# A change to a kernel

A Trainium2 kernel in raw Bass. Each change is traced through the code before it is run; then its result is given, and at the end why.

## The inputs

From the reference program:

~~~python
kernel_name = 'mk_seq_preln_d1_jaxref_r4_84cfb2'
~~~

The reference program's inputs, by name, type and shape:

~~~text
L0_attn_x: float32 [16, 512, 256]
L0_attn_qkv_w: float32 [256, 768]
L0_attn_qkv_b: float32 [768]
L0_attn_proj_w: float32 [256, 256]
L0_attn_proj_b: float32 [256]
L0_attn_norm1_g: float32 [256]
L0_attn_norm1_b: float32 [256]
L0_attn_norm2_g: float32 [256]
L0_attn_norm2_b: float32 [256]
L0_attn_fc1_w: float32 [256, 1024]
L0_attn_fc1_b: float32 [1024]
L0_attn_fc2_w: float32 [1024, 256]
L0_attn_fc2_b: float32 [256]
L0_ffn_alpha: float32 []
L0_ffn_w_gate: float32 [256, 8]
L0_ffn_b_gate: float32 [8]
L0_ffn_W1m: float32 [256, 1024]
L0_ffn_b1m: float32 [1024]
L0_ffn_W2m: float32 [1024, 256]
L0_ffn_b2m: float32 [256]
L0_ffn_W1e: float32 [8, 256, 1024]
L0_ffn_b1e: float32 [8, 1024]
L0_ffn_W2e: float32 [8, 1024, 256]
L0_ffn_b2e: float32 [8, 256]
~~~

## The kernel

This version passes the check below. Parts that the changes do not touch are left out, as marked.

~~~python
from contextlib import ExitStack
import concourse.bass as bass
from concourse import mybir
P = 128
EPS = 1e-5
class Signal:
    def __init__(self, sem, per, unit=1):
        self.sem, self.per, self.unit = sem, per, unit
    def at(self, row, i=0):
        return (row * self.per + i + 1) * self.unit
    def all(self, row):
        return (row + 1) * self.per * self.unit
def build(nc, x, qkv_w, qkv_b, proj_w, proj_b, g1, b1, g2, b2, fc1_w, fc1_b, fc2_w, fc2_b,
# ... lines 14 to 16 left out
    ROWS, T, D = x.shape
    HID = fc1_w.shape[1]
    E = w_gate.shape[1]
    KD, KH, NT = D // P, HID // P, T // P
    HD, RAD = 16, 7
    HS = 4
    QB = P // HS
    NB = T // QB
    KW = 48
    G = 2
    GW = 64
# ... lines 28 to 30 left out
    LEFT = 8
    ZW = LEFT + T + 26
    NCH = 3 * KH
    HALF = 2
    NX = 2 * KH
    RING = 4
    SPLIT = 20
# ... lines 38 to 46 left out
    with ExitStack() as ctx:
        def sb(name, shape, dt=f32):
            return ctx.enter_context(nc.sbuf_tensor(name, shape, dt))
        def pair(name, shape):
            return [sb(f"{name}_hi", shape, f32r), sb(f"{name}_lo", shape, f32r)]
        def signal(name, per=1, unit=1):
            return Signal(ctx.enter_context(nc.semaphore(f"s_{name}")), per, unit)
# ... lines 54 to 65 left out
        acc = sb("acc", [P, NT, D])
# ... lines 67 to 82 left out
        ident = sb("ident", [P, P])
# ... lines 84 to 109 left out
        gates = sb("gates", [P, 2])
        b1x = sb("b1x", [P, 2, KH])
        b2x = tm[:, 0:2, :]
        b2sum = kT[:, LEFT:LEFT + D]
        psB = ctx.enter_context(nc.psum_tensor("psB", [P, 4, 512], f32))
        psA = ctx.enter_context(nc.psum_tensor("psA", [P, 4, 512], f32))
# ... lines 116 to 118 left out
        oG1 = oQK + 2 * KD
        oB1, oG2, oB2 = oG1 + KD, oG1 + 2 * KD, oG1 + 3 * KD
# ... lines 121 to 144 left out
        FIRST = 2 * KD
        NPC = len(pieces)
        def raw_piece(n):
            _, dst, inner = pieces[n]
# ... lines 149 to 153 left out
        def load_piece(eng, n):
            sem = praw[n % RING].sem
            if n == PROJ:
                for gr in range(G):
                    for s in range(HS):
                        first = (G * s + gr) * HD
                        eng.dma_start(raw_piece(n)[first:first + HD], pieces[n][0][gr, s]).then_inc(sem, 16)
            else:
                eng.dma_start(raw_piece(n), pieces[n][0]).then_inc(sem, 16)
        def loaded(n):
            return 16 * sum(G * HS if i == PROJ else 1 for i in range(n % RING, n + 1, RING))
        small_in, rows_in = signal("small_in", 8, 16), signal("rows_in", 8, 16)
        praw = [signal(f"praw{s}", 1, 16) for s in range(RING)]
        eraw = [signal(f"eraw{s}", 2 * NX // RING, 16) for s in range(RING)]
        x_first = [signal(f"x_first{i}", 1, 16) for i in range(NT)]
        xload, store = signal("xload", 1, 16), signal("store", 2, 16)
        consts, zeroed, dzero = signal("consts"), signal("zeroed", 2 + 2 * G), signal("dzero")
        small_ps, small_t = signal("small_ps"), signal("small_t")
        p_hi, p_lo, hbias_s, alpha_s = signal("p_hi"), signal("p_lo"), signal("hbias"), signal("alpha")
        up, gelu, h_hi, h_lo = signal("up"), signal("gelu"), signal("h_hi"), signal("h_lo")
# ... lines 174 to 179 stand in the diff
        vare_first, rstd_first = signal("vare_first", 2 * HALF), signal("rstd_first", 2 * HALF)
        vare, rstd = [signal(f"vare{n}", 2) for n in range(3)], [signal(f"rstd{n}", 1 if n == 0 else 2) for n in range(3)]
        tr1, t1_f0, t1_f1, t1_hi, t1_lo = signal("tr1", KD), signal("t1_f0"), signal("t1_f1"), signal("t1_hi", KD), signal("t1_lo", KD)
        qk, kT_s, qm_even, qm_odd = signal("qk", 4), signal("kT", KD), signal("qm_even", 8), signal("qm_odd", 8)
        val, vs_s, vb_in = signal("val", 2), signal("vs", 4), signal("vb_in", 12, 16)
        score, masked, smax_s, shifted = signal("score", 4), signal("masked", 8), signal("smax", 4), signal("shifted", 4)
        exped, ssum, rinv_s = signal("exped", 4), signal("ssum", 4), signal("rinv", 4)
        normed, trp, pT_s, av = signal("normed", 4), signal("trp", 8), signal("pT", 8), signal("av", 8)
        tA_hi, tA_lo, proj = signal("tA_hi", KD), signal("tA_lo", KD), signal("proj", 2)
        y_s, yb, x1 = signal("y", NT), signal("yb"), signal("x1", 2)
        tr2, t2_f0, t2_f1, t2_hi, t2_lo = signal("tr2", KD), signal("t2_f0"), signal("t2_f1"), signal("t2_hi", KD), signal("t2_lo", KD)
        sx_s, sxb, x2 = signal("sx"), signal("sxb"), signal("x2", 2)
        tr3, z3_hi, z3_lo = signal("tr3", KD), signal("z3_hi", KD), signal("z3_lo", KD)
        router, lg_s, m8_s, idx_s, tw_s, tanh_s = (signal(n) for n in ("router", "lg", "m8", "idx", "tw", "tanh"))
        gate_s, b1x_in, b2x_in, b2_s = signal("gate", 2), signal("b1x_in", 2, 16), signal("b2x_in", 2, 16), signal("b2", 2)
        def split_value(n):
            return n + 1
        def three(eng, dst, a, b, start, stop):
            for n, (u, v) in enumerate(((0, 0), (0, 1), (1, 0))):
                last = eng.matmul(dst, a[u], b[v], start=start and n == 0, stop=stop and n == 2)
            return last
# ... lines 201 to 205 left out
        def unit_scores(u):
            return pr[:, u % 2, :, :, 0:KW].rearrange("p b g k -> p (b g) k")
        HALVES = (range(0, NT // 2), range(NT // 2, NT))
        EXTRA = ((1.0, EPS), (1.0 + EPS, EPS * EPS))
        def values_bank(t, n):
            if n:
                return psA[:, 2, :] if t > 1 else psB[:, 1, :]
            return psA[:, 0 if t else 2, :]
        def proj_bank(t, h):
            return psA[:, 2 if h == 0 else 3 if t else 1, :]
        def turned_bank(t, h):
            return psA[0:PK, h, :] if t else psB[0:PK, 2 + h, :]
        def fc(t, m):
# ... lines 219 to 232 stand in the diff
                    eng.dma_start(dst.rearrange("p i n -> p (i n)"), src.rearrange("p i n -> p (i n)")).then_inc(vb_in.sem, 16)
        block = ctx.enter_context(nc.Block())
        @block.sync
        def _(sp):
            def weights(a, b):
                for n in range(a, b):
                    if n >= RING:
                        sp.wait_ge(p_lo.sem, split_value(n - RING))
                    load_piece(sp, n)
            for i in range(NT):
                sp.dma_start(xin[:, i, :], x[0, i * P:(i + 1) * P, :]).then_inc(x_first[i].sem, 16)
            rows = [(b1e.rearrange("e (c p) -> (e c) p", p=P), oE, E * KH), (b1m.rearrange("(c p) -> c p", p=P), oM, KH),
                    (fc1_b.rearrange("(c p) -> c p", p=P), oF, KH), (qkv_b.rearrange("(c p) -> c p", p=P)[0:2 * KD, :], oQK, 2 * KD),
                    (g1.rearrange("(c p) -> c p", p=P), oG1, KD), (b1.rearrange("(c p) -> c p", p=P), oB1, KD),
                    (g2.rearrange("(c p) -> c p", p=P), oG2, KD), (b2.rearrange("(c p) -> c p", p=P), oB2, KD)]
            for src, to, n in rows:
                sp.dma_start(small[to:to + n, :], src).then_inc(small_in.sem, 16)
# ... lines 250 to 252 left out
            for g in range(G):
                loads.append((bv[:, g * KD * GW:(g + 1) * KD * GW].rearrange("p (c n) -> p c n", c=KD),
                              qkv_b[2 * D:3 * D].rearrange("(o c g n) -> o c g n", o=1, c=KD, g=G)[:, :, g, :].to_broadcast([P, KD, GW])))
            loads += [(b2main[:, :], row(b2m).to_broadcast([P, D])), (wg[:, :, :], w_gate.rearrange("(k p) e -> p k e", p=P)),
                      (bg[:, :], row(b_gate).to_broadcast([P, E])), (al[:, 0:1], row(alpha).to_broadcast([P, 1]))]
            for dst, src in loads:
                sp.dma_start(dst, src).then_inc(rows_in.sem, 16)
            def chosen(f, ex):
                if f:
                    sp.wait_ge(gelu.sem, fc(f, NCH - 1) + 1)
                sp.wait_ge(tr3.sem, tr3.all(f))
                biases = smallT[:, oE:oE + E * KH].rearrange("p (e c) -> p e c", c=KH)
                for e in range(2):
                    sp.dma_start(b2x[:, e, :], b2e[bass.ds(ex[e], 1), :].to_broadcast([P, D])).then_inc(b2x_in.sem, 16)
# ... lines 267 to 273 stand in the diff
                if f >= 0:
                    sp.wait_ge(idx_s.sem, idx_s.at(f))
                    ex = [sp.value_load(idx[0:1, e:e + 1], min_val=0, max_val=E - 1) for e in range(2)]
                loads = 0
                for q, (kind, m) in enumerate(ORDER):
                    if kind == "f" and f >= 0:
                        while loads < NX and loads < m + RING + 1:
                            n, s, e, c = loads, loads % RING, loads // KH, loads % KH
                            if n == 0:
                                chosen(f, ex)
                            elif n == 1 and t < ROWS:
                                windows(sp, t)
                            if n >= RING:
                                sp.wait_ge(w_hi.sem, w_hi.at(f, n - RING))
                                sp.wait_ge(w_lo.sem, w_lo.at(f, n - RING))
                            elif f:
                                sp.wait_ge(w_hi.sem, w_hi.at(f - 1, NX - RING + n))
                                sp.wait_ge(w_lo.sem, w_lo.at(f - 1, NX - RING + n))
                            else:
                                sp.wait_ge(p_lo.sem, split_value(NPC - 1))
                            sp.dma_start(raw[:, s, 0:KD * P].rearrange("p (k n) -> p k n", k=KD),
                                         W1e[bass.ds(ex[e], 1), :, c * P:(c + 1) * P].rearrange("a (k p) n -> p (a k) n", p=P)
                                         ).then_inc(eraw[s].sem, 16)
                            sp.dma_start(raw[:, s, KD * P:],
                                         W2e[bass.ds(ex[e], 1), c * P:(c + 1) * P, :].rearrange("a p n -> p (a n)")
                                         ).then_inc(eraw[s].sem, 16)
                            loads += 1
                    if q == SPLIT and t + 1 < ROWS:
                        sp.wait_ge(sx_s.sem, sx_s.at(t))
                        sp.wait_ge(y_s.sem, y_s.all(t))
# ... lines 304 to 315 stand in the diff
            def const(ins):
                nonlocal made
                made += 1
                ins.then_inc(consts.sem, 1)
                g.wait_ge(consts.sem, made)
            const(g.memset(mhalf[:, :], -0.5))
            const(g.memset(one[:, :], 1.0))
            const(g.memset(ident[:, :], 0.0))
            const(g.affine_select(out=ident[:, :], in_=ident[:, :], compare_op=ALU.not_equal, fill=1.0, base=0,
                                  pattern=[[-1, P]], channel_multiplier=1))
            def power(row, n, adds, tiles=range(NT)):
                lo, w = tiles[0], len(tiles)
                half = 1 if tiles[-1] == NT - 1 else 0
                to = (0, 2 * NT, 3 * NT)[n] + lo
                g.wait_ge(mv_s[n].sem, mv_s[n].at(row, tiles[-1]))
# ... lines 331 to 345 left out
                elif n == 1:
                    g.wait_ge(z1_s.sem, z1_s.all(row))
# ... lines 348 to 351 left out
                g.tensor_tensor(rs[:, to:to + ww], ve[:, lo:lo + ww], mhalf[:, 0:ww], ALU.pow).then_inc(rstd[n].sem, 1)
            def roots(j, a_, b_):
                for h in range(HALF):
                    lo, hi = HALVES[h][0], HALVES[h][-1] + 1
                    g.wait_ge(mv_s[0].sem, mv_s[0].at(0, hi - 1))
                    n = (1 - j) * HALF + h
                    g.tensor_scalar(ve[:, j * NT + lo:j * NT + hi], mv[:, 0, lo:hi, 1], a_, b_, ALU.mult, ALU.add).then_inc(vare_first.sem, 1)
                    g.wait_ge(vare_first.sem, vare_first.at(0, n))
                    g.tensor_tensor(rs[:, j * NT + lo:j * NT + hi], ve[:, j * NT + lo:j * NT + hi], mhalf[:, 0:hi - lo], ALU.pow).then_inc(rstd_first.sem, 1)
            g.memset(vs[:, :, :, :].rearrange("p g i n -> p (g i n)"), 0.0).then_inc(zeroed.sem, 1)
            roots(1, *EXTRA[1])
# ... lines 363 to 365 left out
                const(g.affine_select(out=v, in_=v, compare_op=ALU.is_ge, fill=0.0, base=0, pattern=[[-HD, HS]], channel_multiplier=1))
                const(g.affine_select(out=v, in_=v, compare_op=ALU.is_ge, fill=0.0, base=HD - 1, pattern=[[HD, HS]], channel_multiplier=-1))
            const(g.memset(band[:, :], 0.0))
            for h in range(HS):
                v = band[QB * h:QB * h + QB, :]
# ... lines 371 to 377 stand in the diff
                for n in range(a, b):
                    dst = pieces[n][1]
                    g.wait_ge(p_hi.sem, split_value(n))
                    g.wait_ge(p_lo.sem, split_value(n - 1))
                    g.tensor_tensor(dst[1], raw_piece(n), dst[0].bitcast(f32), ALU.subtract).then_inc(p_lo.sem, 1)
            def split(t, n):
                f, s = t - 1, n % RING
                g.wait_ge(eraw[s].sem, eraw[s].at(f, 2 * (n // RING) + 1))
                if n >= RING:
                    g.wait_ge(down.sem, fc(t, KH + n - RING) + 1)
                elif f:
                    g.wait_ge(down.sem, fc(t - 1, NCH - RING + n) + 1)
                g.tensor_scalar(wx[0][:, s, :], raw[:, s, :], 1.0, 0.0, ALU.mult, ALU.add).then_inc(w_hi.sem, 1)
                g.wait_ge(w_hi.sem, w_hi.at(f, n))
                g.tensor_tensor(wx[1][:, s, :], raw[:, s, :], wx[0][:, s, :].bitcast(f32), ALU.subtract).then_inc(w_lo.sem, 1)
            def norm1_bias(t):
                g.wait_ge(y_s.sem, y_s.all(t))
                g.tensor_tensor(y[:, :, :], y[:, :, :], bproj[:, :].unsqueeze(1).to_broadcast([P, NT, D]), ALU.add).then_inc(yb.sem, 1)
            def shortcut(t):
                g.wait_ge(x1.sem, x1.all(t))
                g.wait_ge(t2_lo.sem, t2_lo.all(t))
                if t > 0:
                    g.wait_ge(acc_s.sem, acc_s.at(t - 1, 1))
                g.tensor_tensor(sx[:, :, :], xin[:, :, :], y[:, :, :], ALU.add).then_inc(sx_s.sem, 1)
                g.wait_ge(sx_s.sem, sx_s.at(t))
# ... lines 403 to 409 stand in the diff
                first, n = GW * gr, 2 + 2 * gr
                g.memset(vb[first:first + LEFT, 0, 0, :], 0.0).then_inc(zeroed.sem, 1)
# ... lines 412 to 417 stand in the diff
                    if t > 0 and q < NQ and ORDER[q][0] == "f" and 3 <= ORDER[q][1] < 3 + RING:
                        split(t, ORDER[q][1] - 3)
                    if t > 0 and q >= 2 and ORDER[q - 2][0] == "f" and KH <= ORDER[q - 2][1] < NCH - RING:
                        split(t, ORDER[q - 2][1] - KH + RING)
                    if t == ROWS:
                        continue
# ... lines 424 to 450 stand in the diff
            for z in zT:
                zeros += [z[:, :, 0:LEFT].bitcast(f32), z[:, :, LEFT + T:ZW].bitcast(f32)]
            for z in zeros:
                v.memset(z, 0.0).then_inc(dzero.sem, 1)
# ... lines 455 to 459 left out
            for i in range(NT):
                if i % 2 == 0:
                    v.wait_ge(rstd_first.sem, rstd_first.at(0, i * HALF // NT))
                v.tensor_scalar(tn[:, i, :], xin[:, i, :], mv[:, 0, i, 0:1], rs[:, NT + i:NT + i + 1], ALU.subtract, ALU.mult).then_inc(z1_s.sem, 1)
            def weights_low(lo, hi):
                for n in range(lo, hi):
# ... lines 466 to 472 stand in the diff
                for i in tiles:
                    if n == 1 and row:
                        v.wait_ge(mv_s[2].sem, mv_s[2].at(row - 1, i))
                    elif n == 0:
# ... lines 477 to 480 left out
                for i in tiles:
# ... lines 482 to 485 left out
            def h_low(t, kind, m, q):
                c = fc(t, m) if kind == "f" else mc(t, m)
                v.wait_ge(h_hi.sem, c + 1)
                v.tensor_tensor(hr[1][:, c % 2, :], hf[:, c % 3, :], hr[0][:, c % 2, :].bitcast(f32), ALU.subtract).then_inc(h_lo.sem, 1)
# ... lines 490 to 503 stand in the diff
                        v.wait_ge(x2.sem, x2.at(f, h))
                        if f:
                            v.wait_ge(store.sem, store.at(f - 1, h))
                    sl, old = (a[:, 2 * h:2 * h + 2, :].rearrange("p i n -> p (i n)") for a in (acc, acc if part else sx))
                    v.scalar_tensor_tensor(sl, psB[:, 2 + h, :], gates[:, part - 1:part] if part else al[:, 1:2], old, ALU.mult, ALU.add).then_inc(acc_s.sem, 1)
# ... lines 509 to 519 stand in the diff
                v.wait_ge(hi.sem, hi.at(t, c))
                v.tensor_tensor(dst[1][:, c, off:off + T], psA[:, bank, :], dst[0][:, c, off:off + T].bitcast(f32), ALU.subtract).then_inc(lo.sem, 1)
            def query_blocks(t, u):
                c, th = divmod(u, 2)
                v.wait_ge(qk.sem, qk.at(t, 2 * c + 1 if c or t else 0))
# ... lines 525 to 528 left out
                src = psA[:, 3 if c or t == 0 else 1, th * UB * QB:(th + 1) * UB * QB].rearrange("p (b q) -> p b q", q=QB)
                for s in range(HS):
                    v.tensor_scalar(qm[:, th, :, s * QB:(s + 1) * QB], src, smallT[:, oQK + c:oQK + c + 1], hmask[:, s:s + 1],
                                    ALU.add, ALU.mult).then_inc(qm_even.sem, 1)
            def values(t, n):
                v.wait_ge(val.sem, val.at(t, n))
                if t == 0 and n == 0:
                    v.wait_ge(zeroed.sem, 1)
                if t:
                    v.wait_ge(vb_in.sem, vb_in.all(t - 1))
                bank = values_bank(t, n)
                for g in range(G):
                    dst = vs[:, g, 2 * n:2 * n + 2, :].rearrange("p i (h e d) -> p i h e d", e=G, d=HD)[:, :, :, g, :]
                    src = bank.rearrange("p (i g n) -> p i g n", i=2, g=G)[:, :, g, :].rearrange("p i (h d) -> p i h d", d=HD)
                    bias = bv[:, g * KD * GW:(g + 1) * KD * GW].rearrange("p (h d) -> p h d", d=HD).unsqueeze(1).to_broadcast([P, 2, KD * HS, HD])
                    v.tensor_tensor(dst, src, bias, ALU.add).then_inc(vs_s.sem, 1)
            def mask(t, u):
                for h in range(2):
                    v.wait_ge(score.sem, score.at(t, u))
                    if u >= 2:
                        v.wait_ge(trp.sem, trp.at(t, 2 * (u - 2) + 1))
                    elif t:
                        v.wait_ge(trp.sem, trp.at(t - 1, 2 * (u + 2) + 1))
                    if u == 0:
                        v.wait_ge(tr1.sem, tr1.all(t))
                    v.scalar_tensor_tensor(
                        pr[:, u % 2, :, h, 0:KW], psA[:, h, 0:UB * KW].rearrange("p (b k) -> p b k", k=KW), HD ** -0.5,
                        band[:, :].unsqueeze(1).to_broadcast([P, UB, KW]), ALU.mult, ALU.add).then_inc(masked.sem, 1)
            def shift(t, u):
# ... lines 558 to 561 left out
                v.tensor_tensor(s, s, smax[:, th, :].unsqueeze(2).to_broadcast([P, UB * G, KW]), ALU.subtract).then_inc(shifted.sem, 1)
            def normalise(t, u):
                th, s = u % 2, unit_scores(u)
                v.wait_ge(exped.sem, exped.at(t, u))
                v.tensor_reduce(smax[:, th, :], s, AX.X, ALU.add).then_inc(ssum.sem, 1)
# ... lines 567 to 569 left out
                v.tensor_tensor(s, s, rinv[:, th, :].unsqueeze(2).to_broadcast([P, UB * G, KW]), ALU.mult).then_inc(normed.sem, 1)
            def attended_low(t, c):
                plain_low(t, c, 2 + c, tA_hi, tA_lo, zT, LEFT)
            def norm2_stats(t):
                for h in range(2):
                    sl = y[:, 2 * h:2 * h + 2, :].rearrange("p i n -> p (i n)")
                    v.wait_ge(proj.sem, proj.at(t, h))
                    v.wait_ge(yb.sem, yb.at(t))
                    v.tensor_tensor(sl, sl, proj_bank(t, h), ALU.add).then_inc(x1.sem, 1)
                    v.wait_ge(x1.sem, x1.at(t, h))
                    stats(t, 1, y, HALVES[h])
            def norm2_apply(t, h):
                v.wait_ge(rstd[1].sem, rstd[1].at(t, h))
                for i in HALVES[h]:
                    v.tensor_scalar(tm[:, i, :], y[:, i, :], mv[:, 1, i, 0:1], rs[:, 2 * NT + i:2 * NT + i + 1], ALU.subtract, ALU.mult).then_inc(z_s.sem, 1)
            def norm3_stats(t):
                for h in range(2):
                    sl = sx[:, 2 * h:2 * h + 2, :].rearrange("p i n -> p (i n)")
                    v.wait_ge((down if h else down_1).sem, mc(t, KH - 1) + 1)
                    v.wait_ge(sxb.sem, sxb.at(t))
                    v.tensor_tensor(sl, sl, psA[:, 2 + h, :], ALU.add).then_inc(x2.sem, 1)
                    v.wait_ge(x2.sem, x2.at(t, h))
                    stats(t, 2, sx, HALVES[h])
            def norm3_apply(t):
                v.wait_ge(tr2.sem, tr2.all(t))
                for i in range(NT):
                    if i % 2 == 0:
                        v.wait_ge(rstd[2].sem, rstd[2].at(t, i * 2 // NT))
                    v.tensor_scalar(tm[:, i, :], sx[:, i, :], mv[:, 2, i, 0:1], rs[:, 3 * NT + i:3 * NT + i + 1], ALU.subtract, ALU.mult).then_inc(z_s.sem, 1)
# ... lines 599 to 601 left out
            def shifts(row):
                v.wait_ge(*((rstd[0].sem, rstd[0].at(row - 1)) if row else (rstd_first.sem, rstd_first.all(0))))
                if row:
                    v.wait_ge(y_s.sem, y_s.all(row - 1))
                v.scalar_tensor_tensor(nb[:, :], mv[:, 0, :, 0], -1.0, rs[:, 0:NT], ALU.mult, ALU.mult).then_inc(nb_s.sem, 1)
            def norm1_z(row):
                v.wait_ge(rstd[0].sem, rstd[0].at(row - 1))
                v.wait_ge(trp.sem, trp.all(row - 1))
                for i in range(NT):
                    v.tensor_scalar(tn[:, i, :], xin[:, i, :], mv[:, 0, i, 0:1], rs[:, NT + i:NT + i + 1], ALU.subtract, ALU.mult).then_inc(z1_s.sem, 1)
            def choose(t):
                v.wait_ge(router.sem, router.at(t))
                v.scalar_tensor_tensor(lg[:, :], (psA[:, 1, 0:E] if t else psB[:, 2, 0:E]), 1.0 / T, bg[:, :], ALU.mult, ALU.add).then_inc(lg_s.sem, 1)
# ... lines 615 to 621 left out
            def route_gates(f):
                v.wait_ge(tanh_s.sem, tanh_s.at(f))
                if f:
                    v.wait_ge(acc_s.sem, acc_s.all(f - 1))
                for k in range(2):
                    v.tensor_scalar(gates[:, k:k + 1], tw[:, 1:2], al[:, 2 + k:3 + k], al[:, 2:3], ALU.mult, ALU.add).then_inc(gate_s.sem, 1)
            def route_bias(f):
# ... lines 629 to 631 left out
                    v.wait_ge(score.sem, score.all(f + 1))
                v.scalar_tensor_tensor(b2sum, b2x[:, 0, :], gates[:, 0:1], b2main[:, :], ALU.mult, ALU.add).then_inc(b2_s.sem, 1)
                v.wait_ge(b2_s.sem, b2_s.at(f, 0))
                v.scalar_tensor_tensor(b2sum, b2x[:, 1, :], gates[:, 1:2], b2sum, ALU.mult, ALU.add).then_inc(b2_s.sem, 1)
            def add_bias(f):
# ... lines 637 to 643 stand in the diff
            for c in range(KD):
                v.tensor_scalar(hbias[:, c, :], hmask[:, :], smallT[:, oQK + c:oQK + c + 1], None, ALU.mult).then_inc(hbias_s.sem, 1)
# ... lines 646 to 652 stand in the diff
                for k in range(2):
                    v.tensor_scalar(al[:, 2 + k:3 + k], al[:, 1:2], k - 0.5, 0.5 - k, ALU.mult, ALU.add).then_inc(alpha_s.sem, 1)
                v.tensor_scalar(b2main[:, :], b2main[:, :], al[:, 1:2], None, ALU.mult).then_inc(alpha_s.sem, 1)
                v.wait_ge(alpha_s.sem, 4)
            for t in range(ROWS + 1):
                f = t - 1
                for q in range(NQ + 2):
                    if q >= 2 and there(ORDER[q - 2][0], t) and ORDER[q - 2][0] == "f" and ORDER[q - 2][1] % KH == KH - 1:
                        gather(t, ORDER[q - 2][1])
                    if t < ROWS:
                        if q == 3:
                            normalise(t, 0)
                        elif q == 9:
# ... lines 666 to 678 stand in the diff
                            if t > 1:
                                values(t, 1)
# ... lines 681 to 688 stand in the diff
                        else:
                            normalise(t, 1)
                    elif q == 4 and t > 0 and t < ROWS:
                        normalise(t, 1)
                    elif q == 5 and t < ROWS:
                        mask(t, 2)
                        shift(t, 2)
                    elif q == 7 and t < ROWS:
                        mask(t, 3)
# ... lines 698 to 738 left out
        def _(a):
# ... lines 740 to 752 left out
            def hidden(t, kind, m):
                c = fc(t, m) if kind == "f" else mc(t, m)
                if kind == "m":
                    src, func, bias = psA[:, m % 2, :], ACT.Gelu, smallT[:, oF + m:oF + m + 1]
                else:
                    src, func = psB[:, m % 2, :], ACT.Gelu_apprx_tanh
                    bias = smallT[:, oM + m:oM + m + 1] if m < KH else b1x[:, (m - KH) // KH, m % KH:m % KH + 1]
# ... lines 760 to 764 left out
                a.activation(hf[:, c % 3, :], src, func, bias=bias).then_inc(gelu.sem, 1)
                a.wait_ge(gelu.sem, c + 1)
                if c >= 2:
                    a.wait_ge(down.sem, c - 1)
                a.activation(hr[0][:, c % 2, :], hf[:, c % 3, :], ACT.Copy).then_inc(h_hi.sem, 1)
            def gained_T(t, tr, f0, f1, hi, bank, gain, bias):
                a.wait_ge(tr.sem, tr.at(t, 0))
                a.activation(zf[0], psA[:, bank, :], ACT.Identity, bias=smallT[:, bias:bias + 1], scale=smallT[:, gain:gain + 1]).then_inc(f0.sem, 1)
                for c in range(KD):
                    a.wait_ge((f1 if c else f0).sem, (f1 if c else f0).at(t))
                    a.activation(zT[0][:, c, LEFT:LEFT + T], zf[c], ACT.Copy).then_inc(hi.sem, 1)
            def keys(t, c):
# ... lines 777 to 784 left out
                a.activation(kT[:, LEFT:LEFT + T], psA[:, 2 if c else 0, :], ACT.Identity, bias=smallT[:, oQK + j:oQK + j + 1]).then_inc(kT_s.sem, 1)
# ... lines 786 to 796 left out
            def norm1_y(t):
# ... lines 798 to 800 left out
                for i in range(NT):
                    a.activation(y[:, i, :], xin[:, i, :], ACT.Identity, bias=nb[:, i:i + 1], scale=rs[:, i:i + 1]).then_inc(y_s.sem, 1)
# ... lines 803 to 813 left out
            def turned(t, u):
                for h in range(2):
# ... lines 816 to 818 left out
                    else:
                        a.wait_ge(t1_lo.sem, t1_lo.all(t))
                    a.activation(pT[0:PK, 4 * h:4 * h + 4, :].rearrange("p b q -> p (b q)"), turned_bank(t, h), ACT.Copy).then_inc(pT_s.sem, 1)
            def attended_high(t, c):
# ... lines 823 to 825 left out
                    a.wait_ge(val.sem, val.all(t))
                a.activation(zT[0][:, c, LEFT:LEFT + T], psA[:, 2 + c, :], ACT.Copy).then_inc(tA_hi.sem, 1)
            gained_T(0, tr1, t1_f0, t1_f1, t1_hi, 0, oG1, oB1)
            weights_high(FIRST - 1, FIRST)
            keys(0, 0)
# ... lines 831 to 836 stand in the diff
                    if q < NQ and there(ORDER[q][0], t):
                        hidden(t, *ORDER[q])
                    if q == 0 and f >= 0:
                        a.wait_ge(tw_s.sem, tw_s.at(f))
                        a.activation(tw[:, 1:2], tw[:, 0:1], ACT.Tanh, scale=0.5).then_inc(tanh_s.sem, 1)
                    if t == ROWS:
                        continue
# ... lines 844 to 888 left out
                    elif q == SPLIT + 8 and t + 1 < ROWS:
                        a.wait_ge(t2_lo.sem, t2_lo.all(t))
                        a.wait_ge(up.sem, mc(t, KH - 1) + 1)
# ... lines 892 to 901 left out
                    elif q == NQ:
                        if t:
                            a.wait_ge(up.sem, fc(t, NCH - 1) + 1)
                            a.wait_ge(router.sem, router.at(t - 1))
                        for c in range(KD):
                            a.wait_ge(tr3.sem, tr3.at(t, c))
                            a.activation(z3[0][:, c, :], psA[:, 2 + c, :], ACT.Identity, accum_out=msum[:, c:c + 1]).then_inc(z3_hi.sem, 1)
# ... lines 909 to 911 left out
        def _(pe):
            def transposes(tr, c, src, bank):
                for i in range(NT):
                    last = pe.transpose(psA[:, bank, i * P:(i + 1) * P], src[:, i, c * P:(c + 1) * P], ident[:, :])
                last.then_inc(tr.sem, 1)
            def chunk_up(t, kind, m):
                if kind == "m":
                    ps, z, off = psA, zT, LEFT
# ... lines 920 to 922 left out
                else:
                    ps, z, off = psB, z3, 0
                    w1, _ = chunk_weights(m)
                    if m == 0:
                        pe.wait_ge(z3_lo.sem, z3_lo.all(t - 1))
                    if m >= KH:
                        pe.wait_ge(w_lo.sem, w_lo.at(t - 1, m - KH))
                    if m >= 2:
                        pe.wait_ge(gelu.sem, fc(t, m - 2) + 1)
                    elif t > 1:
                        pe.wait_ge(gelu.sem, fc(t - 1, NCH - 2 + m) + 1)
                    elif m == 1:
                        pe.wait_ge(vs_s.sem, vs_s.all(1))
                for k in range(KD):
                    if kind == "m" and m == 0:
                        pe.wait_ge(t2_lo.sem, t2_lo.at(t, k))
                    last = three(pe, ps[:, m % 2, :], w1[k], [a[:, k, off:off + T] for a in z], k == 0, k == KD - 1)
                last.then_inc(up.sem, 1)
            def chunk_down(t, kind, m):
                if kind == "m":
                    c, ps, w2, j = mc(t, m), psA, [w[:, m, :] for w in wf2], m
                    if t == 0 and m % 2 == 0:
                        pe.wait_ge(p_lo.sem, split_value(SECOND + m // 2))
                else:
                    c, ps, w2, j = fc(t, m), psB, chunk_weights(m)[1], m % KH
                    if t == 1 and m < KH and m % 2 == 0:
                        pe.wait_ge(p_lo.sem, split_value(NPC - KH // 2 + m // 2))
                def tokens(i):
                    a = [h[:, c % 2, i * P:(i + 1) * P] for h in hr]
                    return three(pe, ps[:, 2 + i // 2, (i % 2) * D:(i % 2 + 1) * D], a, w2, j == 0 and i % 2 == 0, j == KH - 1 and i % 2 == 1)
                pe.wait_ge(h_lo.sem, c + 1)
                for h in range(2):
                    if j == 0 and kind == "m":
                        pe.wait_ge(x1.sem, x1.at(t, h))
                    elif j == 0 and m:
                        pe.wait_ge(acc_s.sem, acc_s.at(t - 1, 2 * (m // KH - 1) + h))
                    elif j == 0 and t > 1:
# ... lines 960 to 966 stand in the diff
                for k in range(KD):
                    if c == 0:
                        pe.wait_ge(t1_lo.sem, t1_lo.at(t, k))
                    last = three(pe, psA[:, bank, :], [w[:, k, col:col + P] for w in wqkv], [z[:, k, LEFT:LEFT + T] for z in zT], k == 0, k == KD - 1)
                last.then_inc(qk.sem, 1)
            def values(t, n, parts=range(2)):
                bank = values_bank(t, n)
                for j in parts:
                    to = LEFT + (2 * n + j) * P
                    for k in range(KD):
                        last = three(pe, bank[:, j * D:(j + 1) * D].rearrange("p (g c n) -> p g c n", g=G, c=KD), [z[:, k, to:to + P] for z in zT],
                                     [w[:, k, 2 * D:].rearrange("p (c g n) -> p g c n", c=KD, g=G) for w in wqkv], k == 0, k == KD - 1)
# ... lines 979 to 1034 left out
            def project(t, parts):
                for h in range(2):
                    for j in range(2):
                        i = 2 * h + j
                        for k in parts:
                            last = three(pe, proj_bank(t, h)[:, j * D:(j + 1) * D], [z[:, k, LEFT + i * P:LEFT + (i + 1) * P] for z in zT],
# ... lines 1041 to 1043 left out
            def route(t):
                pe.wait_ge(z3_hi.sem, z3_hi.all(t))
                for k in range(KD):
                    last = pe.matmul(psA[:, 1, 0:E] if t else psB[:, 2, 0:E], msum[:, k:k + 1].to_broadcast([P, P]), wg[:, k, :], start=k == 0, stop=k == KD - 1)
                last.then_inc(router.sem, 1)
            def next_norm(row):
                pe.wait_ge(z1_s.sem, z1_s.all(row))
                for c in range(KD):
                    pe.wait_ge(gelu.sem, mc(row - 1, KH - 2 + c) + 1)
                    transposes(tr1, c, tn, c)
# ... lines 1054 to 1061 stand in the diff
                    for i in HALVES[h]:
                        last = pe.transpose(psA[:, c, i * P:(i + 1) * P], tn[:, i, c * P:(c + 1) * P], ident[:, :])
                    if h:
                        last.then_inc(tr1.sem, 1)
# ... lines 1066 to 1072 stand in the diff
            pe.wait_ge(p_lo.sem, split_value(3))
            project_qk(0, 0, 1, 0)
            pe.wait_ge(rows_in.sem, rows_in.all(0))
            values(0, 0)
            for t in range(ROWS + 1):
                f = t - 1
                for q in range(NQ + 2):
                    if q < NQ and there(ORDER[q][0], t):
                        chunk_up(t, *ORDER[q])
                    if q == SPLIT + 8 and t == 0:
# ... lines 1083 to 1165 left out
                    elif q == NQ + 1:
# ... lines 1167 to 1170 left out
                        elif t:
                            pe.wait_ge(gelu.sem, mc(t, KH - 1) + 1)
# ... lines 1173 to 1197 left out
~~~

## The check

Each version is built for the chip and then run in the instruction-level simulator with its race detector on. The run must end, and the outputs must be finite and agree with the reference within bounds. A version can fail by a data race, a semaphore race, a deadlock, NaN or inf, wrong values, a read of memory that it has not written, or a refusal by the build. The simulator fills memory that was never written with NaN and refuses most reads of bytes that still belong to an earlier tile.

## Change 1, to the kernel above

~~~diff
--- before.py
+++ after.py
@@ -174,6 +174,7 @@
         down_1, down = signal("down_1"), signal("down")
         w_hi, w_lo = signal("w_hi", NX), signal("w_lo", NX)
         acc_s, acc_b = signal("acc", 6), signal("acc_b")
+        last_b, last_down, last_acc, last_store = signal("last_b", 2), signal("last_down"), signal("last_acc"), signal("last_store", 1, 16)
         nb_s = signal("nb")
         z1_s, z_s = signal("z1", NT), signal("z", 2 * NT)
         st_s, mv_s = [signal(f"st{n}", NT) for n in range(3)], [signal(f"mv{n}", NT) for n in range(3)]
@@ -219,14 +220,14 @@
             return CHUNK["f", t - 1, m]
         def mc(t, m):
             return CHUNK["m", t, m]
-        def windows(eng, t):
+        WINDOWS = ((0, 0, P - LEFT, LEFT, range(1, NT), 1), (0, LEFT, 0, KW - LEFT, range(NT), 0),
+                   (1, 0, QB - LEFT, KW, range(NT), 0), (2, 0, 2 * QB - LEFT, KW, range(NT), 0),
+                   (3, 0, 3 * QB - LEFT, QB + LEFT, range(NT), 0), (3, QB + LEFT, 0, KW - QB - LEFT, range(0, NT - 1), -1))
+        def windows(eng, t, some=WINDOWS):
             eng.wait_ge(vs_s.sem, vs_s.all(t))
             if t:
                 eng.wait_ge(av.sem, av.all(t - 1))
-            for s, key, at, n, tiles, back in (
-                    (0, 0, P - LEFT, LEFT, range(1, NT), 1), (0, LEFT, 0, KW - LEFT, range(NT), 0),
-                    (1, 0, QB - LEFT, KW, range(NT), 0), (2, 0, 2 * QB - LEFT, KW, range(NT), 0),
-                    (3, 0, 3 * QB - LEFT, QB + LEFT, range(NT), 0), (3, QB + LEFT, 0, KW - QB - LEFT, range(0, NT - 1), -1)):
+            for s, key, at, n, tiles, back in some:
                 for gr in range(G):
                     dst = vb[GW * gr + key:GW * gr + key + n, s, tiles[0]:tiles[-1] + 1, :]
                     src = vs[at:at + n, gr, tiles[0] - back:tiles[-1] + 1 - back, :]
@@ -267,7 +268,7 @@
                     sp.dma_start(b1x[:, e, :], biases[:, bass.ds(ex[e], 1), :].rearrange("p a c -> p (a c)")).then_inc(b1x_in.sem, 16)
             weights(FIRST, 2 * RING)
             sp.wait_ge(zeroed.sem, zeroed.all(0))
-            windows(sp, 0)
+            windows(sp, 0, WINDOWS[:4])
             weights(2 * RING, 17)
             for t in range(ROWS + 1):
                 f = t - 1
@@ -304,12 +305,22 @@
                         sp.dma_start(xin[:, :, :], x[t + 1, :, :].rearrange("(i p) n -> p i n", p=P)).then_inc(xload.sem, 16)
                         if t == 0:
                             weights(17, NPC)
-                if f >= 0:
+                if t == ROWS:
+                    def tokens(a, b):
+                        return out[f, a * P:b * P, :].rearrange("(i p) n -> p i n", p=P)
+                    sp.wait_ge(acc_s.sem, acc_s.at(f, 4))
+                    sp.dma_start(tokens(0, 2), acc[:, 0:2, :]).then_inc(store.sem, 16)
+                    sp.wait_ge(last_acc.sem, last_acc.at(0))
+                    sp.dma_start(tokens(2, 3), acc[:, 2:3, :]).then_inc(last_store.sem, 16)
+                    sp.wait_ge(acc_s.sem, acc_s.at(f, 5))
+                    sp.dma_start(tokens(3, 4), acc[:, 3:4, :]).then_inc(store.sem, 16)
+                elif f >= 0:
                     for h in range(2):
                         sp.wait_ge(acc_s.sem, acc_s.at(f, 4 + h))
                         sp.dma_start(out[f, h * T // 2:(h + 1) * T // 2, :].rearrange("(i p) n -> p i n", p=P),
                                      acc[:, 2 * h:2 * h + 2, :]).then_inc(store.sem, 16)
             sp.wait_ge(store.sem, store.all(ROWS - 1))
+            sp.wait_ge(last_store.sem, last_store.at(0))
         @block.gpsimd
         def _(g):
             made = 0
@@ -371,7 +382,6 @@
                 const(g.affine_select(out=v, in_=v, compare_op=ALU.is_ge, fill=-1e30, base=RAD - LEFT, pattern=[[1, KW]], channel_multiplier=-1))
                 const(g.affine_select(out=v, in_=v, compare_op=ALU.is_ge, fill=-1e30, base=LEFT + RAD, pattern=[[-1, KW]], channel_multiplier=1))
             assert made == N_CONST, made
-            roots(0, *EXTRA[0])
             g.wait_ge(dzero.sem, 7)
             g.wait_ge(rows_in.sem, rows_in.all(0))
             def weights(a, b):
@@ -403,7 +413,7 @@
                 if t == 0:
                     g.wait_ge(h_lo.sem, mc(0, 0) + 1)
                 g.tensor_tensor(sx[:, :, :], sx[:, :, :], bfc2[:, :].unsqueeze(1).to_broadcast([P, NT, D]), ALU.add).then_inc(sxb.sem, 1)
-            g.wait_ge(rstd_first.sem, rstd_first.all(0))
+            g.wait_ge(rstd_first.sem, rstd_first.at(0, HALF - 1))
             g.memset(vb[HP:GW, :, :, :].rearrange("p s i n -> p (s i n)"), 0.0).then_inc(zeroed.sem, 1)
             g.wait_ge(zeroed.sem, 2)
             for gr in range(G):
@@ -412,6 +422,7 @@
                 g.wait_ge(zeroed.sem, n + 1)
                 g.memset(vb[first:first + KW, HS - 1, NT - 1, :], 0.0).then_inc(zeroed.sem, 1)
                 g.wait_ge(zeroed.sem, n + 2)
+            roots(0, *EXTRA[0])
             weights(4, 8)
             for t in range(ROWS + 1):
                 for q in range(NQ + 2):
@@ -424,27 +435,28 @@
                     if q == 2 and t == 0:
                         g.wait_ge(normed.sem, normed.at(0, 3))
                         norm1_bias(0)
-                        weights(8, 13)
+                        weights(8, 12)
                     elif q == 7 and t:
                         norm1_bias(t)
                     elif q == 14:
                         for h in range(2):
                             power(t, 1, EXTRA[:1], HALVES[h])
+                        if t == 0:
+                            weights(12, 13)
                     elif q == SPLIT - 1:
                         shortcut(t)
                         if t == 0:
                             weights(13, 17)
                     elif q == SPLIT + 4 and t + 1 < ROWS:
+                        if t == 0:
+                            weights(17, 18)
                         power(t + 1, 0, EXTRA)
-                    elif q == SPLIT + 5 and t == 0:
-                        g.wait_ge(z1_s.sem, z1_s.all(1))
-                        weights(17, 19)
                     elif q == SPLIT + 9:
                         for h in range(2):
                             power(t, 2, EXTRA[:1], HALVES[h])
                     elif q == NQ and t == 0:
                         g.wait_ge(z_s.sem, z_s.all(0))
-                        weights(19, NPC)
+                        weights(18, NPC)
         @block.vector
         def _(v):
             zeros = [kT[:, 0:LEFT], kT[:, LEFT + T:ZW], pr[:, 1, :, :, KW:].rearrange("p b g k -> p (b g) k")]
@@ -466,7 +478,7 @@
                     dst = pieces[n][1]
                     v.wait_ge(p_hi.sem, split_value(n))
                     v.tensor_tensor(dst[1], raw_piece(n), dst[0].bitcast(f32), ALU.subtract).then_inc(p_lo.sem, 1)
-            weights_low(0, FIRST - 1)
+            weights_low(0, FIRST - 2)
             v.wait_ge(small_ps.sem, 1)
             v.tensor_copy(smallT[:, :], psA[:, 3, 0:NSM]).then_inc(small_t.sem, 1)
             def stats(row, n, src, tiles=range(NT)):
@@ -490,14 +502,25 @@
             def gather(t, m):
                 f, part = t - 1, m // KH
                 for h in range(2):
+                    if h and t == ROWS and part == 2:
+                        v.wait_ge(acc_s.sem, acc_s.at(f, 3))
+                        for i, sem in ((2, last_down), (3, down)):
+                            v.wait_ge(sem.sem, sem.at(0) if i == 2 else fc(t, m) + 1)
+                            v.scalar_tensor_tensor(acc[:, i, :], psB[:, 3, (i - 2) * D:(i - 1) * D], gates[:, 1:2], acc[:, i, :], ALU.mult, ALU.add
+                                                   ).then_inc((last_acc if i == 2 else acc_s).sem, 1)
+                        continue
                     if h:
                         v.wait_ge(down.sem, fc(t, m) + 1)
                     else:
                         v.wait_ge(down_1.sem, fc(t, m) + 1)
                     if part == 1 and h == 0:
                         v.wait_ge(gate_s.sem, gate_s.all(f))
-                    if part == 2:
+                    if part == 1 and t == ROWS:
+                        v.wait_ge(last_b.sem, last_b.at(0, h))
+                    elif part == 2 and t < ROWS:
                         v.wait_ge(acc_b.sem, acc_b.at(f))
+                    elif part == 2:
+                        v.wait_ge(acc_s.sem, acc_s.at(f, 2 + h))
                     elif part:
                         v.wait_ge(acc_s.sem, acc_s.at(f, h))
                     else:
@@ -509,11 +532,13 @@
             def gained_low(hi, lo, c, gained):
                 v.wait_ge(hi.sem, hi.at(gained, c))
                 v.tensor_tensor(zT[1][:, c, LEFT:LEFT + T], zf[c], zT[0][:, c, LEFT:LEFT + T].bitcast(f32), ALU.subtract).then_inc(lo.sem, 1)
-            def gained_T(t, tr, f1, hi, lo, bank, gain, bias):
+            def gained_second(t, tr, f1, bank, gain, bias):
                 v.wait_ge(tr.sem, tr.at(t, 1))
                 if t == 0:
                     v.wait_ge(small_t.sem, 1)
                 v.tensor_scalar(zf[1], psA[:, bank, :], smallT[:, gain + 1:gain + 2], smallT[:, bias + 1:bias + 2], ALU.mult, ALU.add).then_inc(f1.sem, 1)
+            def gained_T(t, tr, f1, hi, lo, bank, gain, bias):
+                gained_second(t, tr, f1, bank, gain, bias)
                 for c in range(KD):
                     gained_low(hi, lo, c, t)
             def plain_low(t, c, bank, hi, lo, dst, off):
@@ -637,7 +662,15 @@
                 v.wait_ge(b2_s.sem, b2_s.all(f))
                 v.wait_ge(acc_s.sem, acc_s.at(f, 3))
                 v.tensor_tensor(acc[:, :, :], acc[:, :, :], b2sum.unsqueeze(1).to_broadcast([P, NT, D]), ALU.add).then_inc(acc_b.sem, 1)
-            gained_T(0, tr1, t1_f1, t1_hi, t1_lo, 1, oG1, oB1)
+            def add_bias_half(f, h):
+                sl = acc[:, 2 * h:2 * h + 2, :]
+                v.wait_ge(b2_s.sem, b2_s.all(f))
+                v.wait_ge(acc_s.sem, acc_s.at(f, h))
+                v.tensor_tensor(sl, sl, b2sum.unsqueeze(1).to_broadcast([P, 2, D]), ALU.add).then_inc(last_b.sem, 1)
+            gained_second(0, tr1, t1_f1, 1, oG1, oB1)
+            weights_low(FIRST - 2, FIRST - 1)
+            for c in range(KD):
+                gained_low(t1_hi, t1_lo, c, 0)
             weights_low(FIRST - 1, FIRST)
             v.wait_ge(consts.sem, N_CONST)
             v.wait_ge(small_t.sem, 1)
@@ -646,7 +679,6 @@
             query_blocks(0, 0)
             v.wait_ge(rows_in.sem, rows_in.all(0))
             values(0, 0)
-            shifts(0)
             def alphas():
                 v.tensor_scalar(al[:, 1:2], al[:, 0:1], 0.1, 1.0, ALU.max, ALU.min).then_inc(alpha_s.sem, 1)
                 v.wait_ge(alpha_s.sem, 1)
@@ -666,13 +698,16 @@
                             normalise(t, 3)
                         elif q == 15:
                             norm2_apply(t, 1)
+                    if q == 0 and t == 1:
+                        mask(t, 0)
                     if q < NQ and there(ORDER[q][0], t):
                         h_low(t, *ORDER[q], q)
                     if q == 0:
                         if f >= 0:
                             route_gates(f)
                         if t < ROWS:
-                            mask(t, 0)
+                            if t != 1:
+                                mask(t, 0)
                             if t == 0:
                                 values(t, 1)
                             shift(t, 0)
@@ -681,8 +716,12 @@
                     elif q == 1 and t < ROWS:
                         mask(t, 1)
                         shift(t, 1)
-                    elif q == 18 and f >= 0:
+                        if t == 0:
+                            shifts(t)
+                    elif q == 18 and 0 <= f < ROWS - 1:
                         add_bias(f)
+                    elif t == ROWS and q in (13, 14):
+                        add_bias_half(f, q - 13)
                     elif q == 3 and t < ROWS:
                         if t:
                             query_blocks(t, 2)
@@ -831,6 +870,8 @@
             a.wait_ge(hbias_s.sem, KD)
             query_blocks(0, 1)
             weights_high(4, 8)
+            a.wait_ge(zeroed.sem, zeroed.all(0))
+            windows(a, 0, WINDOWS[4:])
             for t in range(ROWS + 1):
                 f = t - 1
                 for q in range(NQ + 2):
@@ -960,7 +1001,9 @@
                         pe.wait_ge(acc_s.sem, acc_s.at(t - 2, 4 + h))
                     elif j == 0:
                         pe.wait_ge(lg_s.sem, lg_s.at(0))
-                    tokens(2 * h)
+                    first = tokens(2 * h)
+                    if h and t == ROWS and m == NCH - 1:
+                        first.then_inc(last_down.sem, 1)
                     tokens(2 * h + 1).then_inc((down if h else down_1).sem, 1)
             def project_qk(t, c, which, bank):
                 col = which * D + c * P
@@ -1054,8 +1097,10 @@
             def warm(n):
                 for _ in range(n):
                     pe.matmul(psB[:, 0, :], wqkv[0][:, 0, 0:P], wqkv[0][:, 0, 0:T], start=True, stop=True)
-            WARM = {3: 9, 4: 5, 5: 4, 7: 5, 8: 6, 10: 4, 11: 4, 12: 1, 14: 12, 16: 8, 31: 1}
+            WARM = {3: 9, 4: 5, 5: 4, 7: 4, 8: 13, 10: 4, 11: 3, 14: 16, 16: 8, 31: 1}
             pe.wait_ge(consts.sem, 4)
+            for _ in range(9):
+                pe.matmul(psB[:, 0, 0:P], ident[:, :], ident[:, :], start=True, stop=True)
             for h in range(2):
                 pe.wait_ge(z1_s.sem, z1_s.at(0, 2 * h + 1))
                 for c in range(KD):
@@ -1066,7 +1111,7 @@
             pe.wait_ge(small_in.sem, small_in.all(0))
             pe.transpose(psA[:, 3, 0:NSM], small[:, :], ident[0:NSM, 0:NSM]).then_inc(small_ps.sem, 1)
             pe.wait_ge(p_hi.sem, split_value(1))
-            warm(5)
+            warm(10)
             pe.wait_ge(p_lo.sem, split_value(2))
             pe.wait_ge(small_t.sem, 1)
             project_qk(0, 0, 0, 3)
~~~

### Trace

1. The hunks, in order.
- New signals `last_b` (per 2), `last_down`, `last_acc`, `last_store`.
- `windows` takes a subset `some` of `WINDOWS`; SP issues `WINDOWS[:4]` for row 0.
- SP: the last row's store is split into tokens 0-1, 2 and 3, with a final wait on `last_store`.
- GpSimd: `roots(0, ...)` moves behind the `vb` memsets; the `rstd_first` wait drops to `at(0, HALF - 1)`; pieces 12, 17, 18 move.
- VectorE: piece `FIRST - 2` is split later; `gather` gets a last-row path on `psB[:, 3]`; `gained_second` and `add_bias_half` are new; `shifts(0)` moves to q == 1; `mask(1, 0)` moves before `h_low`; `add_bias` is skipped for the last row.
- ScalarE issues `WINDOWS[4:]` for row 0.
- TensorE: `last_down` is raised in `chunk_down`; `WARM` is retuned; nine `ident` matmuls go into `psB[:, 0, 0:P]`; `warm(10)`.

2. Shapes. A projection or `tokens` bank holds two slices of width D in 512 columns, and `transposes` fills one bank with NT slices of 128. So D = 256, KD = 2, NT = 4, T = 512, FIRST = 4.

3. Window count. `vb_in` has per 12, unit 16. SP issues 4 × G = 8 DMAs and ScalarE 2 × G = 4, total 12, so `vb_in.all(0)` = 192 is still reached. The six destinations are disjoint in (s, key range, tiles). ScalarE waits `zeroed.all(0)` = 6 and, inside `windows`, `vs_s.all(0)` = 4. ScalarE is a legal issuer of a plain copy.

4. Can ScalarE's wait on `vs_s` = 4 hang? VectorE raises 3 and 4 in `values(0, 1)` at q == 0, after `mask(0, 0)`, which waits `score.at(0, 0)`. The scores need `keys(0, 0)` and the query blocks, which ScalarE issues before the new wait. `weights_high(4, 8)` also precedes it. `zeroed` = 6 comes from GpSimd before `weights(4, 8)`. The TensorE lines that issue `values(0, 1)` are left out. No cycle appears in the printed lines.

5. `roots`. `roots(1)` gives `rstd_first` 1 and 2 (n = 0, 1), and `at(0, 1)` = 2 covers both. `roots(0)` still runs second, giving 3 and 4. It writes `rs[:, 0:NT]`, read by `shifts(0)` behind `rstd_first.all(0)` = 4. `norm1_y` needs `nb`, which `shifts(0)` now writes at q == 1; the waits of `norm1_y` and its call point are left out.

6. Piece order on `p_lo`. GpSimd runs 4-7, 8-11, 12, 13-16, 17, 18 onward, ascending, and each waits `p_lo` ≥ n. On VectorE pieces 0-1, 2, 3 stay ascending. Piece 2 now follows `gained_second(0)`, which waits `tr1.at(0, 1)` and `small_t` = 1; TensorE raises `tr1` and `small_ps` before `pe.wait_ge(p_lo.sem, split_value(2))`, so that wait is met. The removed wait `z1_s.all(1)` before piece 17 raises a question about overlap of its destination; `pieces` is left out.

7. Added `ident` matmuls. `consts` ≥ 4 covers `mhalf`, `one`, the `ident` memset and its select. The following TensorE writers of `psB[:, 0]` start their own groups, and MATMULs complete in program order. This closes.

8. `acc_s` on the last row (t = ROWS, f = ROWS − 1). Part 0 gives `at(f, 0)`, `at(f, 1)`; part 1 gives 2, 3; part 2, h = 0 gives 4; i = 2 raises `last_acc`; i = 3 gives 5. Six increments, as `per` = 6 requires. Part 1 waits `last_b.at(0, h)` = 1, 2, raised at q = 13, 14 after `acc_s.at(f, h)`. Whether those q fall between the part 0 and part 1 gathers depends on `ORDER`, which is left out. SP's three stores wait `at(f, 4)`, `last_acc` = 1, `at(f, 5)`; `store` gets two increments of 16 and the final wait is on the full total.

9. `last_down` and bank 3. In `chunk_down` with t = ROWS, m = NCH − 1, h = 1:
`first = tokens(2 * h)` writes `ps[:, 2 + i // 2, (i % 2) * D:...]` with i = 2, that is `psB[:, 3, 0:256]`, and `first.then_inc(last_down.sem, 1)`.
`tokens(2 * h + 1)` follows with no wait, i = 3, three matmuls into `psB[:, 3, 256:512]`, and raises `down`.
Both slices lie in one 2 KiB bank, on all 128 partitions.

10. The VectorE side. For i = 2 it waits `acc_s.at(f, 3)`, long passed, then `v.wait_ge(sem.sem, sem.at(0) ...)` on `last_down` = 1, then reads `psB[:, 3, 0:D]`. Is that read ordered against the `tokens(3)` writes? It is ordered after `tokens(2)` only. The earlier wait of this `gather` on a TensorE signal is `down_1` ≥ `fc(t, m) + 1`, raised by `tokens(1)`, which comes before both. The wait on `down` stands after the read, for i = 3. TensorE waits on nothing from VectorE between `tokens(2)` and `tokens(3)`; the `pe.wait_ge` lines in the `h` loop apply to j == 0, and here j = KH − 1. So the read and the three writes of `tokens(3)` have no order.

11. Do disjoint columns make it safe? The Trainium skill, "PSUM — Partial Sum Buffer", states that two engines on the same bank and quadrant at once collide even at different columns, a TensorE write against a VectorE read included, and that PSUM is to be guarded by bank. The quadrants are the same here. The old code waited `down` before any read of bank 3, which ordered it after all writes. The new i = 2 read is a bank conflict by construction.

12. One more property of that read: `stop` is set only for `i % 2 == 1`, so the bank's group is still open when columns 0-255 are read. The same page allows a synchronised read of a partial sum, and those columns have their last write in `tokens(2)`, so the values alone would be complete. The fault traced here is the missing order.

13. `mask(1, 0)` before `h_low` at q == 0: it waits `score.at(1, 0)`, `trp.at(0, 5)`, `tr1.all(1)`. A cycle would need TensorE to wait on that `h_lo` before the scores; the lines placing the scores are left out.

14. Weighing. The counts on `vb_in`, `rstd_first`, `p_lo`, `acc_s` and `store` agree. The places in steps 5, 6, 8 and 13 rest on omitted lines and show no fault in print. The unordered pair in steps 9 to 11 exists on every schedule, in the last `gather`. The forecast is a failure by a PSUM bank conflict on `psB[:, 3]` between VectorE's read of token 2 and TensorE's writes of token 3.

Verdict before the run: it fails with a data race (chance of passing: 14 in 100).

### Result

The version failed with a data race.

~~~text
PsumBankConflict: PSUM bank conflict (core 0): DVE READ(psB) and the earlier PE WRITE(psB) both use PSUM bank 3, partitions 0-31, and nothing orders them: the earlier instruction is PE instruction #15479 and engine DVE is only synchronized with PE instructions through #15476.
Prior Instruction I-33360 :  PE Matmult out=[dt.float32@psB_set+1792:[[2048, 128], [1, 256]]] in=[dt.float32r@wx_hi_set+1792:[[2048, 128], [1, 256]], dt.float32r@hr_lo_set+896:[[1024, 128], [1, 128]]] start_tensor_calc=False stop_tensor_calc=True tile_size=(128, 128) tile_position=(0, 0)  update:S[s_down]++1
Current Instruction I-10965 : DVE TensorScalarPtr wait:S[s_last_down]>=1 out=[dt.float32@acc_set+512:[[1024, 128], [1, 256]]] in=[dt.float32@psB_set+1536:[[2048, 128], [1, 256]], dt.float32@gates_set+1:[[2, 128], [1, 1]], dt.float32@acc_set+512:[[1024, 128], [1, 256]]] op0=AluOpType.mult reverse0=False op1=AluOpType.add reverse1=False apply_transpose=False is_tensor_scalar_addr=False is_scalar_tensor_tensor=True is_tensor_tensor_scan=False negate_second_output=False  update:S[s_last_acc]++1
~~~

## Trying a fix

Steps 9 to 11 found it: DVE I-10965 waits only `s_last_down`, while PE #15479 of `tokens(3)`, which raises `s_down`, writes psB bank 3. Token 3 needs its own bank throughout part 2; waiting `down` would undo the early read.

~~~diff
--- before.py
+++ after.py
@@ -507,5 +507,5 @@
                         for i, sem in ((2, last_down), (3, down)):
                             v.wait_ge(sem.sem, sem.at(0) if i == 2 else fc(t, m) + 1)
-                            v.scalar_tensor_tensor(acc[:, i, :], psB[:, 3, (i - 2) * D:(i - 1) * D], gates[:, 1:2], acc[:, i, :], ALU.mult, ALU.add
+                            v.scalar_tensor_tensor(acc[:, i, :], (psB if i == 2 else psA)[:, 3, (i - 2) * D:(i - 1) * D], gates[:, 1:2], acc[:, i, :], ALU.mult, ALU.add
                                                    ).then_inc((last_acc if i == 2 else acc_s).sem, 1)
                         continue
@@ -991,5 +991,7 @@
                 def tokens(i):
                     a = [h[:, c % 2, i * P:(i + 1) * P] for h in hr]
-                    return three(pe, ps[:, 2 + i // 2, (i % 2) * D:(i % 2 + 1) * D], a, w2, j == 0 and i % 2 == 0, j == KH - 1 and i % 2 == 1)
+                    alone = t == ROWS and m >= 2 * KH and i >= 2
+                    bank = (psA if alone and i == 3 else ps)[:, 2 + i // 2, :]
+                    return three(pe, bank[:, (i % 2) * D:(i % 2 + 1) * D], a, w2, j == 0 and (alone or i % 2 == 0), j == KH - 1 and (alone or i % 2 == 1))
                 pe.wait_ge(h_lo.sem, c + 1)
                 for h in range(2):
~~~

Token 3 accumulates in `psA[:, 3]` for all KH chunks, with its own start and stop, so the token 2 read shares no bank with later writes. Earlier readers of psA bank 3 are likely covered by the `z3_lo.all(t - 1)` wait at m == 0. No semaphore count changes. The risk is an omitted user of that bank on the last pass, or a fault in the final stores hidden so far; both look unlikely. Chance of passing: 87 in 100.

The patched version passed the check.

The run confirms that, in the simulator, the read of token 2 no longer conflicts with the writes of token 3, and that no further fault followed; the patched version was not run on a chip. The patch cures the fault and keeps the early read and the split store. It gives up only `psA` bank 3 during part 2 of the last pass. That the left-out lines leave this bank free was a guess, which the pass supports.

## Why change 1 failed

The rule comes from the Trainium skill, "PSUM — Partial Sum Buffer": two engines on one bank and quadrant need an order, even at disjoint columns. Before the change, `v.wait_ge(down.sem, fc(t, m) + 1)` preceded the read of bank 3 in `gather`, so all of `tokens(3)` came first. On a chip an overlap raises `PSUM_COLLISION` and the reader mostly gets wrong data (not run).

The trace in hindsight. Steps 9 to 11 decided it: they named the pair that the message reports. One sentence of step 11 is too wide: the old wait on `down` preceded only the read of bank 3 in `gather`, while ScalarE's `turned` also reads `psB[0:PK, 3, :]` through `turned_bank(0, 1)` and is not behind that wait. Step 4 gives the query blocks to ScalarE alone: ScalarE issues `query_blocks(0, 1)`, but VectorE issues `query_blocks(0, 0)`, also ahead of its loop.

Steps 4, 5, 6, 8 and 13 rested on left-out lines. Apart from the operand line in `gather`, the patched version keeps those hunks unchanged, so in the simulator the ScalarE `windows`, the moved `shifts(0)`, the removed `z1_s.all(1)` wait, the placing of `add_bias_half` and the moved `mask(1, 0)` raise no fault. D = 256 from step 2 is confirmed by the access patterns in the message.

To carry over. When a change adds an earlier semaphore so that a reader can start on part of a PSUM result, check whether TensorE still writes any column of the same bank and quadrant after that increment without waiting for the read; if so, order the read and those writes, or put the two parts in different banks or quadrants.
